# A change to a kernel

A Trainium2 kernel in raw Bass. Each change is traced through the code before it is run; then its result is given, and at the end why.

## The inputs

From the reference program:

~~~python
kernel_name = 'mk_hybrid_d1_jaxref_r8_807b40'
~~~

The reference program's inputs, by name, type and shape:

~~~text
L0_attn_a_x: float32 [2, 2048, 128]
L0_attn_a_w_qkv: float32 [128, 3072]
L0_attn_a_w_conv: float32 [16, 1, 13, 1]
L0_attn_a_w_fc: float32 [1024, 128]
L0_attn_a_b_fc: float32 [128]
L0_attn_b_W_attn: float32 [128, 384]
L0_attn_b_b_attn: float32 [384]
L0_attn_b_W_proj: float32 [128, 128]
L0_attn_b_b_proj: float32 [128]
L0_ffn_w_gate: float32 [352, 128]
L0_ffn_w_up: float32 [352, 128]
L0_ffn_w_down: float32 [128, 352]
~~~

## The kernel

This version passes the check below. Parts that the changes do not touch are left out, as marked.

~~~python
from contextlib import ExitStack
import concourse.bass as bass
from concourse import mybir
F32 = mybir.dt.float32
BF16 = mybir.dt.bfloat16
ALU = mybir.AluOpType
ACT = mybir.ActivationFunctionType
AX = mybir.AxisListType.X
P = 128
B, N = 2, 2048
NT = N // P
TILES = B * NT
H, DH, M = 16, 64, 32
SEG = N // M
HM = H * M
KW = 13
HALO = KW // 2
WO = 114
WI = WO + 2 * HALO
NW = 3
GRP = NW * WO
NG = -(-N // GRP)
NPAD = NG * GRP + 2 * HALO
HG = 4
U = HG * B
CH = H * DH // P
ITERS = 6
F = 352
FK = (P, P, F - 2 * P)
BLK = 16
PN = TILES // 2
QN = TILES // 4
FILL = 4
HB, D = 16, 8
QD = 4
QW = QD * P
RG = 4
HR = HB // RG
VW = D + HR * D
RND = 4194304.0
RND_MIN = RND * (1.0 + 2.0 ** -7)
GATE_BANK, X_BANK, T_BANK, OUT_BANK = 0, 7, 5, 5
FRONT_A, FRONT_B, SCORE_BANK, STATE_BANK, NUM_BANK = 7, 0, 1, 5, 6
ATT_FILL = {13: -4, 19: -3, 25: -2, 31: -1}
LIN_FILL = {27: -4, 28: -3, 29: -2, 31: -1}
TIE = 1.0 - 2.0 ** -23
SQ = (RND / 6.0) ** 0.5
def build(nc, x_d, wqkv_d, wqkvT_d, band_d, wfc_d, bfc_d, wattn_d, battn_d, wproj_d, bproj_d,
          wg_d, wu_d, wd_d, eye_d, scaled_eye_d, tri_d, blockmask_d, headones_d, rowhead_d, valid_d, centre_d, out_d):
    with ExitStack() as ctx:
        def sb(name, shape, dt=F32):
            return ctx.enter_context(nc.sbuf_tensor(name, shape, dt))
        class Signals(dict):
            def __missing__(self, name):
                self[name] = ctx.enter_context(nc.semaphore(name))
                return self[name]
        s = Signals()
        def need(eng, name, value):
            if not (isinstance(value, int) and value <= 0):
                eng.wait_ge(s[name], value)
        X = sb("X", [P, TILES, P])
# ... lines 62 to 69 left out
        def part(n):
            used[0] += n
            return arena[:, used[0] - n:used[0]]
        AT = arena[:, :].rearrange("p (g n) -> p g n", g=HG)
        XN = part(TILES * P).rearrange("p (t c) -> p t c", c=P)
# ... lines 75 to 79 left out
        XNT = xnt[:, :].rearrange("p (b n) -> p b n", b=B)
# ... lines 81 to 122 left out
        NWT = 6 * P + F
# ... lines 124 to 131 left out
        xblk = sb("xblk", [P, 3, QD * P // BLK])
        hblk = [sb("hblk0", [P, 3, 2 * F // BLK]), sb("hblk1", [P, 3, 2 * F // BLK])]
# ... lines 134 to 152 left out
        state, ynT = ([part(P) for _ in range(2)] for _ in range(2))
        qbd = [t[:, :].rearrange("p (h t) -> p h t", t=QW) for t in (wqkv, sb("qbd1", [P, HR * QW]))]
        vbd = [t[:, 0:QD * HB * VW].rearrange("p (k n) -> p k n", k=QD) for t in (early0, early1)]
        ps = ctx.enter_context(nc.psum_tensor("ps", [P, 8, 512], F32))
        psf = ps[:, :, :].rearrange("p a b -> p (a b)")
        def banks(k, n, width):
            return psf[:, k * 512:(k + n) * 512].rearrange("p (u n) -> p u n", n=width)
        def ffn_tiles(p, n):
            return p * TILES + n
        def ffn_pairs(p, n):
            return p * PN + n
        def ffn_quads(p, n):
            return p * QN + n
        def x_bank(q):
            return T_BANK if q > 0 else GATE_BANK
        def up_banks(r):
            return ps[:, 1 + 2 * (r % 2):3 + 2 * (r % 2), 0:F]
        def lin_states(n):
            return n - n // NT if n > 0 else 0
        block = ctx.enter_context(nc.Block())
        @block.sync
        def _(sp):
            xv = x_d.rearrange("b (t p) c -> p (b t) c", p=P)
            for q in range(TILES // QD):
                sp.dma_start(X[:, q * QD:(q + 1) * QD, :], xv[:, q * QD:(q + 1) * QD, :]).then_inc(s[f"x_loaded{q}"], 16)
            sp.wait_ge(s["wn_zeroed"], 1)
            for j, w in enumerate((wg_d, wu_d)):
                sp.dma_start(wn[:, 3 * j * P:(3 * j + 2) * P].rearrange("p (c n) -> p c n", n=P),
                             w[0:2 * P, :].rearrange("(c p) n -> p c n", p=P)).then_inc(s["ffn_loaded"], 16)
                sp.dma_start(wn[0:FK[2], (3 * j + 2) * P:(3 * j + 3) * P], w[2 * P:F, :]).then_inc(s["ffn_loaded"], 16)
            sp.dma_start(wn[:, 6 * P:NWT], wd_d).then_inc(s["ffn_loaded"], 16)
            for t, d in ((eye, eye_d), (kI, scaled_eye_d), (valid, valid_d), (tri, tri_d), (blockmask, blockmask_d),
# ... lines 185 to 194 left out
                sp.dma_start(bias_qk[:, k:k + 1], battn_d[k * P:(k + 1) * P].rearrange("(p a) -> p a", a=1)).then_inc(s["b_loaded"], 16)
            sp.dma_start(bias_v[:, :], battn_d[2 * P:3 * P].rearrange("(a n) -> a n", a=1).to_broadcast([P, P])).then_inc(s["b_loaded"], 16)
            sp.dma_start(wproj[:, :], wproj_d).then_inc(s["b_loaded"], 16)
            sp.dma_start(bproj[:, :], bproj_d.rearrange("(a n) -> a n", a=1).to_broadcast([P, P])).then_inc(s["b_loaded"], 16)
            ov = out_d.rearrange("b (t p) c -> p (b t) c", p=P)
            for k in range(QN):
                sp.wait_ge(s["f_x_done"], ffn_pairs(1, 2 * k + 2))
                sp.dma_start(ov[:, QD * k:QD * (k + 1), :], X[:, QD * k:QD * (k + 1), :]).then_inc(s["stored"], 16)
            sp.wait_ge(s["stored"], 16 * QN)
        @block.gpsimd
        def _(g):
            tt = nc.gpsimd.tensor_tensor
            def blocks(t):
                return t.rearrange("p (k j) -> p k j", j=BLK)
            def ffn(p):
                def scales(name, b, n):
                    g.wait_ge(s[name + "_absmax"], n)
                    nc.gpsimd.tensor_scalar(out=b[:, 2, :], in0=b[:, 0, :], scalar1=1.0 / 6.0, scalar2=1e-12, op0=ALU.mult,
                                            op1=ALU.max).then_inc(s[name + "_scale"], 1)
                def quantise_x(q):
                    n = ffn_quads(p, q)
                    g.wait_ge(s["fx_moved"], n + 1)
                    need(g, "fx_quant", n)
                    tt(out=xgrid, in0=xmoved, in1=xoff[:, :], op=ALU.subtract).then_inc(s["fx_grid"], 1)
                    g.wait_ge(s["fx_grid"], n + 1)
                    need(g, "fx_T", n)
                    tt(out=blocks(xquant.rearrange("p k c -> p (k c)")), in0=blocks(xgrid),
                       in1=xblk[:, 2, :].unsqueeze(2).broadcast_to([P, QD * P // BLK, BLK]), op=ALU.mult).then_inc(s["fx_quant"], 1)
                def quantise_h(r):
                    n, k = ffn_pairs(p, r), r % 2
                    g.wait_ge(s["fh_moved"], n + 1)
                    need(g, "fh_quant", n)
                    tt(out=hgrid, in0=hmoved[k], in1=hoff[k][:, :], op=ALU.subtract).then_inc(s["fh_grid"], 1)
                    g.wait_ge(s["fh_grid"], n + 1)
                    need(g, "fh_T", n - 1)
                    tt(out=blocks(hquant[k].rearrange("p k n -> p (k n)")), in0=blocks(hgrid),
                       in1=hblk[k][:, 2, :].unsqueeze(2).broadcast_to([P, 2 * F // BLK, BLK]), op=ALU.mult).then_inc(s["fh_quant"], 1)
                def residual(r):
                    g.wait_ge(s["f_down_copied"], ffn_pairs(p, r + 1))
                    tt(out=X[:, 2 * r:2 * r + 2, :], in0=X[:, 2 * r:2 * r + 2, :], in1=down[r % 2],
                       op=ALU.add).then_inc(s["f_x_done"], 1)
                def step(r):
                    q = (r + FILL) // 2
                    if r % 2 == 0 and q < QN:
                        need(g, "fx_quant", ffn_quads(p, q))
                        scales("fx", xblk, ffn_quads(p, q + 1))
                    if 0 <= r < PN:
                        need(g, "fh_quant", ffn_pairs(p, r - 1))
                        scales("fh", hblk[r % 2], ffn_pairs(p, r + 1))
                    if 0 <= r - 1 < PN:
                        quantise_h(r - 1)
                    if r % 2 and q < QN:
                        quantise_x(q)
                    if p == 0 and 0 <= r - 3 < PN:
                        residual(r - 3)
                    if p == 0 and r >= 6 and r % 2 == 0:
                        layernorm_moments(2, (r - 6) // 2)
                return step
            g.memset(wn, 0.0).then_inc(s["wn_zeroed"], 1)
            for b in range(B):
                g.memset(XNT[:, b, 0:HALO], 0.0)
                g.memset(XNT[:, b, HALO + N:NPAD], 0.0)
            for k, c in enumerate((1e-5, -0.5, -1.0, RND * 4.0 / 3.0)):
                g.memset(lnc[:, k:k + 1], c)
# ... lines 259 to 264 left out
            def layernorm_moments(p, q):
                g.wait_ge(s["stats_done"], p * TILES + (q + 1) * QD)
                tiles = slice(q * QD, (q + 1) * QD)
                def const(k):
                    return lnc[:, k:k + 1].broadcast_to([P, QD])
                steps = ((0, mv[:, tiles, 1], const(0), ALU.add), (1, ln[:, 0, tiles], const(1), ALU.pow),
                         (2, mv[:, tiles, 0], const(2), ALU.mult), (3, ln[:, 2, tiles], ln[:, 1, tiles], ALU.mult))
                for k, (o, i0, i1, op) in enumerate(steps):
                    if k in (1, 3):
                        g.wait_ge(s["moment_step"], p * TILES + q * QD + k)
                    tt(out=ln[:, o, tiles], in0=i0, in1=i1, op=op).then_inc(s["moment_step"], 1)
# ... lines 276 to 280 left out
            tt(out=blocks(wq), in0=blocks(wn), in1=blk[:, 2, :].unsqueeze(2).broadcast_to([P, NWT // BLK, BLK]),
               op=ALU.mult).then_inc(s["w_quant"], 1)
            g.wait_ge(s["a_loaded"], 16 * 5)
            g.wait_ge(s["consts_loaded"], 16 * 8)
# ... lines 285 to 293 left out
            def lin_norm(q):
                g.wait_ge(s["moment_step"], 2 * TILES + (q + 1) * QD)
                need(g, "lin_xT_done", q)
                for k in range(QD):
                    t = q * QD + k
                    last = nc.gpsimd.tensor_scalar(out=xb[:, k, :], in0=X[:, t, :], scalar1=rstd[:, t:t + 1],
                                                   scalar2=shift[:, t:t + 1], op0=ALU.mult, op1=ALU.add)
                last.then_inc(s["lin_xb_done"], 1)
                g.wait_ge(s["lin_xb_done"], q + 1)
                tt(out=X[:, q * QD:(q + 1) * QD, :], in0=X[:, q * QD:(q + 1) * QD, :],
                   in1=bproj[:, :].unsqueeze(1).broadcast_to([P, QD, P]), op=ALU.add).then_inc(s["lin_bias_added"], 1)
            def lin_cap(q, t, ready, done):
                g.wait_ge(s[ready], q + 1)
                nc.gpsimd.tensor_scalar(out=t, in0=t, scalar1=1.0, scalar2=0.0, op0=ALU.min, op1=ALU.max).then_inc(s[done], 1)
            def lin_qk(q):
                g.wait_ge(s["lin_kcum_done"], q + 1)
                need(g, "lin_den_done", q)
                tt(out=qk, in0=phq[q % 2], in1=kcum[q % 2], op=ALU.mult).then_inc(s["lin_qk_done"], 1)
            def lin_select(n):
                g.wait_ge(s["lin_raw_copied"], n + 1)
                need(g, "lin_num_done", n - 1)
                nc.gpsimd.affine_select(out=masked[n % 2][:, 8:16, :], in_=raw.rearrange("p (h t) -> p h t", t=P),
                                        pattern=[[0, 8], [1, P]], compare_op=ALU.is_ge, fill=0.0, base=0,
                                        channel_multiplier=-1).then_inc(s["lin_masked_pool"], 1)
# ... lines 318 to 356 left out
        def _(a):
            act = nc.scalar.activation
            def held(name, value):
                a.wait_ge(s[name], value)
                a.nop(nofuse=True)
# ... lines 362 to 397 left out
            def att3_exp(n, b):
                held("s3_max", n + 1)
                act(P3, psf[:, 0:N], ACT.Exp, bias=m3[:, 0, b:b + 1],
                    accum_out=m3[:, 1, b:b + 1]).then_inc(s["s3_exp"], 1)
            def att3_copies(n):
                for k in (1, 3):
                    held("p3T_done", 4 * n + k + 1)
                    act(P3T[:, 4 * k:4 * k + 4, :], banks(5, 1, P), ACT.Copy).then_inc(s["p3T_copied_act"], 1)
            def att3_value(n, b, hg):
                held("av_done", n + 1)
                held("s3_recip", n + 1)
                act(y3[:, bass.ds(2 * hg + b, 1), :], ps[:, 6, 0:P].unsqueeze(1), ACT.Copy,
                    scale=m3[:, 2, b:b + 1]).then_inc(s["y3_done"], 1)
            def stage_g3(hg):
                act(g3s[:, :, :], G3[:, :, bass.ds(hg * P, P)], ACT.Copy).then_inc(s["g3_staged"], 1)
# ... lines 413 to 432 left out
            def att1_stage(b, i):
                act(xw[:, :], xnt[:, bass.ds(i * GRP + b * NPAD, GRP + 2 * HALO)], ACT.Copy).then_inc(s["xw_staged"], 1)
            def att1_exp(n):
                for w in range(NW):
                    held("s1_shifted", NW * n + w + 1)
                    act(S1v[:, w, :], S1v[:, w, :], ACT.Exp).then_inc(s["s1_exp"], 1)
            def att1_copy(n):
                held("conv_done", n + 1)
                act(AT[:, :, bass.ds(n * GRP, GRP)], ps[:, 4:8, 0:GRP], ACT.Copy).then_inc(s["conv_copied"], 1)
# ... lines 442 to 455 left out
            def ffn(p):
                def normalise(q):
                    n = ffn_quads(p, q)
                    a.wait_ge(s["moment_step"], (p + p + 1) * TILES + (q + 1) * QD)
                    need(a, "fx_moved", n)
                    for k in range(QD):
                        t = q * QD + k
                        last = act(ps[:, X_BANK, k * P:(k + 1) * P], X[:, t, :], ACT.Identity, scale=rstd[:, t:t + 1],
                                   bias=shift[:, t:t + 1])
                    last.then_inc(s["fx_norm"], 1)
                def xT_copy(q):
                    n = ffn_quads(p, q)
                    a.wait_ge(s["fx_T"], n + 1)
                    need(a, "f_up", ffn_tiles(p, (q - 1) * QD))
                    act(xT[q % 2], ps[:, x_bank(q), :].rearrange("p (k c) -> p k c", k=QD), ACT.Copy).then_inc(s["fx_T_copied"], 1)
                def silu(t):
                    n = ffn_tiles(p, t)
                    a.wait_ge(s["f_gate"], n + 1)
                    need(a, "f_h", n - 1)
                    act(sil[t % 2], ps[:, GATE_BANK, 0:F], ACT.Silu).then_inc(s["f_silu"], 1)
                def hT_copy(r):
                    n = ffn_pairs(p, r)
                    need(a, "f_down", n - 1)
                    for k in range(2):
                        a.wait_ge(s["fh_T"], 2 * n + k + 1)
                        act(hT[r % 2][:, k, :, :], ps[:, T_BANK + k, 0:3 * P].rearrange("p (c n) -> p c n", c=3),
                            ACT.Copy).then_inc(s["fh_T_copied"], 1)
                def down_copy(r):
                    n = ffn_pairs(p, r)
                    a.wait_ge(s["f_down"], n + 1)
                    need(a, "f_x_done", n - 1)
                    act(down[r % 2], ps[:, T_BANK + 1, 0:2 * P].rearrange("p (k c) -> p k c", k=2), ACT.Copy).then_inc(s["f_down_copied"], 1)
                def offset_x(q):
                    n = ffn_quads(p, q)
                    a.wait_ge(s["fx_ratio"], n + 1)
                    need(a, "fx_grid", n)
                    act(xoff[:, :], ps[:, X_BANK, :], ACT.Abs, scale=RND).then_inc(s["fx_abs"], 1)
                def offset_h(r):
                    n = ffn_pairs(p, r)
                    a.wait_ge(s["fh_ratio"], n + 1)
                    need(a, "fh_grid", n - 1)
                    act(hoff[r % 2][:, :].rearrange("p (k n) -> p k n", k=2), up_banks(r), ACT.Abs, scale=RND).then_inc(s["fh_abs"], 1)
                def step(r):
                    q = (r + FILL) // 2
                    if r == -FILL:
                        normalise(0)
                    if 0 <= r - 2 < PN:
                        hT_copy(r - 2)
                    if 0 <= r + 1 < PN:
                        silu(2 * r + 2)
                    if 0 <= r - 2 < PN and p == 0:
                        down_copy(r - 2)
                    if r % 2 == 0 and 0 < q <= QN:
                        xT_copy(q - 1)
                    if 0 <= r + 1 < PN:
                        silu(2 * r + 3)
                    if 0 <= r < PN:
                        offset_h(r)
                    if r % 2 == 0 and q < QN:
                        offset_x(q)
                    if r % 2 and q + 1 < QN:
                        normalise(q + 1)
                return step
            step0, step1 = ffn(0), ffn(1)
            def lin_xbT(q):
                a.wait_ge(s["lin_xT_done"], q + 1)
                need(a, "lin_v_done", q)
                act(xbT, ps[:, FRONT_A, :], ACT.Copy).then_inc(s["lin_xbT_copied"], 1)
            def lin_exps(q):
                a.wait_ge(s["lin_q_done"], q + 1)
                need(a, "lin_phq_done", q)
                act(eq, ps[:, FRONT_B, :], ACT.Exp, bias=bias_qk[:, 0:1]).then_inc(s["lin_eq_done"], 1)
                a.wait_ge(s["lin_k_done"], q + 1)
                need(a, "lin_phk_done", q)
                act(ek, ps[:, FRONT_A, :], ACT.Exp, bias=bias_qk[:, 1:2]).then_inc(s["lin_ek_done"], 1)
            def lin_pk(q):
                a.wait_ge(s["lin_pkT_done"], q + 1)
                need(a, "lin_state_added", lin_states((q - 1) * QD))
                act(pk[q % 2], ps[:, FRONT_A, :].rearrange("p (k c) -> p k c", c=P), ACT.Copy).then_inc(s["lin_pk_copied"], 1)
            def lin_spread(q):
                a.wait_ge(s["lin_rden_done"], q + 1)
                need(a, "lin_rdenT_done", q)
                act(rdenB.rearrange("p (k h i) -> p k h i", k=QD, i=D), rden.unsqueeze(3).broadcast_to([P, QD, HB, D]),
                    ACT.Copy).then_inc(s["lin_rden_spread"], 1)
            def lin_raw(n):
                a.wait_ge(s["lin_s23_done"], n + 1)
                need(a, "lin_masked_pool", n)
                act(raw.rearrange("p (a n) -> p a n", a=2), ps[:, SCORE_BANK + 2:SCORE_BANK + 4, :], ACT.Copy).then_inc(s["lin_raw_copied"], 1)
            def lin_yT(n):
                a.wait_ge(s["lin_num_done"], n + 1)
                need(a, "lin_proj_done", n - 1)
                act(ynT[n % 2], ps[:, NUM_BANK, 0:P], ACT.Copy).then_inc(s["lin_yT_copied"], 1)
# ... lines 548 to 562 left out
            for n in range(TILES):
# ... lines 564 to 576 left out
                if n in LIN_FILL:
                    if LIN_FILL[n] == -FILL:
                        a.wait_ge(s["lin_qn_done"], QN)
                    step1(LIN_FILL[n])
            for r in range(PN + 3):
                step1(r)
        @block.vector
        def _(v):
            tt, ts, stt = nc.vector.tensor_tensor, nc.vector.tensor_scalar, nc.vector.scalar_tensor_tensor
            reduce, copy, recip = nc.vector.tensor_reduce, nc.vector.tensor_copy, nc.vector.reciprocal
            def tile_stats(p, t):
                nc.vector.bn_stats(out=stats[:, t, :], in_=X[:, t, :]).then_inc(s["stats_raw"], 1)
                v.wait_ge(s["stats_raw"], p * TILES + t + 1)
                nc.vector.bn_aggr(out=mv[:, t, :], in_=stats[:, t, :]).then_inc(s["stats_done"], 1)
            def normalise_quad(q):
                v.wait_ge(s["moment_step"], (q + 1) * QD)
                for t in range(q * QD, (q + 1) * QD):
                    ts(out=XN[:, t, :], in0=X[:, t, :], scalar1=rstd[:, t:t + 1], scalar2=shift[:, t:t + 1],
                       op0=ALU.mult, op1=ALU.add).then_inc(s["xn_done"], 1)
            for q in range(TILES // QD):
                v.wait_ge(s[f"x_loaded{q}"], 16)
# ... lines 598 to 603 left out
            def by_block(t):
                return t.rearrange("p (k j) -> p k j", j=BLK)
            reduce(out=blk[:, 0, :], in_=by_block(wn), axis=AX, op=ALU.max, apply_absolute_value=True).then_inc(s["w_chain"], 1)
            v.wait_ge(s["w_chain"], 1)
            ts(out=blk[:, 2, :], in0=blk[:, 0, :], scalar1=1.0 / 6.0, scalar2=1e-12, op0=ALU.mult,
               op1=ALU.max).then_inc(s["w_chain"], 1)
            v.wait_ge(s["w_chain"], 2)
            recip(out=blk[:, 1, :], in_=blk[:, 2, :]).then_inc(s["w_chain"], 1)
            v.wait_ge(s["w_chain"], 3)
            stt(out=by_block(kv), in0=by_block(wn), scalar=TIE, in1=blk[:, 1, :].unsqueeze(2).broadcast_to([P, NWT // BLK, BLK]),
                op0=ALU.mult, op1=ALU.mult).then_inc(s["w_chain"], 1)
            v.wait_ge(s["w_abs"], 1)
            ts(out=offset[:, :], in0=offset[:, :], scalar1=RND_MIN, scalar2=None, op0=ALU.max).then_inc(s["w_chain"], 1)
            v.wait_ge(s["w_chain"], 5)
            tt(out=prod, in0=kv, in1=offset[:, :], op=ALU.add).then_inc(s["w_chain"], 1)
            for b in range(B):
                v.wait_ge(s["xnT_copied"], NT // 4 * (b + 1))
                reduce(out=xl[:, b, :], in_=XNT[:, b, HALO:HALO + N].rearrange("p (m l) -> p m l", l=SEG),
                       axis=AX, op=ALU.add).then_inc(s["landmark_sums"], 1)
            v.wait_ge(s["sim2_done"], 1)
            for c in range(4):
# ... lines 625 to 627 left out
            v.wait_ge(s["sim2_copied"], 1)
            reduce(out=a2s[:, 0, :], in_=a2[:, :, :], axis=AX, op=ALU.max).then_inc(s["a2_chain"], 1)
            v.wait_ge(s["a2_chain"], 1)
            tt(out=a2[:, :, :], in0=a2[:, :, :], in1=a2s[:, 0, :].unsqueeze(2).broadcast_to([P, U, M]),
               op=ALU.subtract).then_inc(s["a2_shifted"], 1)
            v.wait_ge(s["a2_exp"], 1)
            reduce(out=a2s[:, 1, :], in_=a2[:, :, :], axis=AX, op=ALU.add).then_inc(s["a2_chain"], 1)
            v.wait_ge(s["a2_chain"], 2)
            recip(out=a2s[:, 2, :], in_=a2s[:, 1, :]).then_inc(s["a2_chain"], 1)
            v.wait_ge(s["a2_chain"], 3)
            tt(out=a2[:, :, :], in0=a2[:, :, :], in1=a2s[:, 2, :].unsqueeze(2).broadcast_to([P, U, M]),
               op=ALU.mult).then_inc(s["a2_chain"], 1)
            v.wait_ge(s["a2_chain"], 4)
            v.wait_ge(s["filled"], 1)
            for c in range(4):
                last = copy(out=a_bd[32 * c:32 * c + 32, :, 32 * c:32 * c + 32], in_=a2[32 * c:32 * c + 32, :, :])
            last.then_inc(s["abd_done"], 1)
            reduce(out=a2s[:, 3, :], in_=a2[:, :, :], axis=AX, op=ALU.add).then_inc(s["a2_chain"], 1)
            v.wait_ge(s["a2_chain"], 5)
            reduce(out=small[:, 0:1], in_=a2s[:, 3, :], axis=AX, op=ALU.max).then_inc(s["a2_chain"], 1)
            v.wait_ge(s["aT_copied"], 1)
            reduce(out=a2s[:, 4, :], in_=aT_bd, axis=AX, op=ALU.add).then_inc(s["a2_chain"], 1)
            v.wait_ge(s["a2_chain"], 7)
            reduce(out=small[:, 1:2], in_=a2s[:, 4, :], axis=AX, op=ALU.max).then_inc(s["sums_done"], 1)
            v.wait_ge(s["sums_rows_done"], 1)
            reduce(out=row[:, 0:2], in_=ps[0:1, 6, 0:2 * P].rearrange("p (k n) -> p k n", n=P), axis=AX,
                   op=ALU.max).then_inc(s["a2_chain"], 1)
            v.wait_ge(s["a2_chain"], 8)
            tt(out=row[:, 2:3], in0=row[:, 0:1], in1=row[:, 1:2], op=ALU.mult).then_inc(s["a2_chain"], 1)
            v.wait_ge(s["a2_chain"], 9)
            recip(out=row[:, 3:4], in_=row[:, 2:3]).then_inc(s["norm_done"], 1)
# ... lines 659 to 661 left out
            ts(out=z, in0=aT_bd, scalar1=small[:, 2:3], scalar2=None, op0=ALU.mult)
            ts(out=zT[:, :, :], in0=a_bd, scalar1=small[:, 2:3], scalar2=None, op0=ALU.mult).then_inc(s["z0_done"], 1)
            with v.Fori(0, ITERS) as i:
                for hf in range(2):
# ... lines 666 to 673 left out
                for hf in range(2):
                    v.wait_ge(s["zT_done"], 2 * i + hf + 1)
                    ts(out=zT[:, 4 * hf:4 * hf + 4, :], in0=banks(6 + hf, 1, P), scalar1=0.25, scalar2=None,
                       op0=ALU.mult).then_inc(s["zT_copied"], 1)
            def att3_max(n, b):
                v.wait_ge(s["s3_done"], n + 1)
                reduce(out=m3[:, 0, b:b + 1], in_=psf[:, 0:N], axis=AX, op=ALU.max, negate=True).then_inc(s["s3_max"], 1)
            def att3_copies(n, b):
                for k in (0, 2):
                    v.wait_ge(s["p3T_done"], 4 * n + k + 1)
                    ts(out=P3T[:, 4 * k:4 * k + 4, :], in0=banks(4, 1, P), scalar1=1.0, scalar2=None,
                       op0=ALU.mult).then_inc(s["p3T_copied_dve"], 1)
                v.wait_ge(s["s3_exp"], n + 1)
                recip(out=m3[:, 2, b:b + 1], in_=m3[:, 1, b:b + 1]).then_inc(s["s3_recip"], 1)
# ... lines 688 to 696 left out
            def att1(n, i):
                v.wait_ge(s["s1_done"], n + 1)
                reduce(out=r1[:, 0, :], in_=psf[0:WI, 0:NW * HM].rearrange("p (k m) -> p k m", m=M), axis=AX,
                       op=ALU.max).then_inc(s["s1_max"], 1)
                v.wait_ge(s["s1_max"], n + 1)
                def heads(t):
                    return t.rearrange("p (h m) -> p h m", m=M)
                def spread(k, w):
                    return r1[:, k, w * H:(w + 1) * H].unsqueeze(2).broadcast_to([WI, H, M])
# ... lines 706 to 715 left out
                tt(out=r1[:, 3, :].rearrange("p (w h) -> p w h", h=H),
                   in0=r1[:, 2, :].rearrange("p (w h) -> p w h", h=H),
                   in1=valid[:, bass.ds(i * NW, NW)].unsqueeze(2).broadcast_to([WI, NW, H]),
                   op=ALU.mult).then_inc(s["s1_scale"], 1)
                v.wait_ge(s["s1_scale"], n + 1)
                need(v, "conv_done", n)
                for w in range(NW):
                    tt(out=heads(A1v[:, w, :]), in0=heads(S1v[:, w, :]), in1=spread(3, w),
                       op=ALU.mult).then_inc(s["a1_done"], 1)
            for b in range(B):
                att1(b * NG, 0)
                with v.Fori(1, NG) as i:
                    att1(i + b * NG, i)
            def att_out(n):
                v.wait_ge(s["att_out_done"], n + 1)
                tt(out=X[:, n, :], in0=ps[:, OUT_BANK + n % 2, 0:P], in1=X[:, n, :], op=ALU.add).then_inc(s["att_x_done"], 1)
            def ffn(p):
                def pair(t):
                    return t.rearrange("p (k n) -> p k n", k=2)
                def blocks(t):
                    return t.rearrange("p k (b j) -> p k b j", j=BLK)
                def inverse(name, b, n):
                    v.wait_ge(s[name + "_scale"], n + 1)
                    recip(out=b[:, 1, :], in_=b[:, 2, :]).then_inc(s[name + "_inverse"], 1)
                def x_blocks():
                    return ps[:, X_BANK:X_BANK + 1, :]
                def absmax_x(q):
                    n = ffn_quads(p, q)
                    v.wait_ge(s["fx_norm"], n + 1)
                    reduce(out=xblk[:, 0, :].unsqueeze(1), in_=blocks(x_blocks()), axis=AX, op=ALU.max,
                           apply_absolute_value=True).then_inc(s["fx_absmax"], 1)
                def ratio_x(q):
                    n = ffn_quads(p, q)
                    inverse("fx", xblk, n)
                    v.wait_ge(s["fx_inverse"], n + 1)
                    stt(out=blocks(x_blocks()), in0=blocks(x_blocks()), scalar=TIE,
                        in1=xblk[:, 1, :].unsqueeze(1).unsqueeze(3).broadcast_to([P, 1, QD * P // BLK, BLK]), op0=ALU.mult,
                        op1=ALU.mult).then_inc(s["fx_ratio"], 1)
                def clamp(name, off, n):
                    v.wait_ge(s[name + "_abs"], n + 1)
                    ts(out=off[:, :], in0=off[:, :], scalar1=RND_MIN, scalar2=None, op0=ALU.max).then_inc(s[name + "_offset"], 1)
                def move_x(q):
                    n = ffn_quads(p, q)
                    clamp("fx", xoff, n)
                    v.wait_ge(s["fx_offset"], n + 1)
                    need(v, "fx_grid", n)
                    tt(out=xmoved, in0=ps[:, X_BANK, :], in1=xoff[:, :], op=ALU.add).then_inc(s["fx_moved"], 1)
                def gated(t):
                    n = ffn_tiles(p, t)
                    v.wait_ge(s["f_silu"], n + 1)
                    v.wait_ge(s["f_up"], n + 1)
                    up = up_banks(t // 2)[:, t % 2, :]
                    tt(out=up, in0=up, in1=sil[t % 2], op=ALU.mult).then_inc(s["f_h"], 1)
                def absmax_h(r):
                    v.wait_ge(s["f_h"], ffn_tiles(p, 2 * r + 2))
                    reduce(out=pair(hblk[r % 2][:, 0, :]), in_=blocks(up_banks(r)), axis=AX, op=ALU.max,
                           apply_absolute_value=True).then_inc(s["fh_absmax"], 1)
                def ratio_h(r):
                    n = ffn_pairs(p, r)
                    v.wait_ge(s["fh_inverse"], n + 1)
                    stt(out=blocks(up_banks(r)), in0=blocks(up_banks(r)), scalar=TIE,
                        in1=pair(hblk[r % 2][:, 1, :]).unsqueeze(3).broadcast_to([P, 2, F // BLK, BLK]), op0=ALU.mult,
                        op1=ALU.mult).then_inc(s["fh_ratio"], 1)
                def move_h(r):
                    n = ffn_pairs(p, r)
                    clamp("fh", hoff[r % 2], n)
                    v.wait_ge(s["fh_offset"], n + 1)
                    need(v, "fh_grid", n - 1)
                    tt(out=pair(hmoved[r % 2]), in0=up_banks(r), in1=pair(hoff[r % 2][:, :]), op=ALU.add).then_inc(s["fh_moved"], 1)
                def residual(r):
                    v.wait_ge(s["f_down"], ffn_pairs(p, r + 1))
                    tt(out=X[:, 2 * r:2 * r + 2, :], in0=ps[:, T_BANK + 1, 0:2 * P].rearrange("p (k c) -> p k c", k=2),
                       in1=X[:, 2 * r:2 * r + 2, :], op=ALU.add).then_inc(s["f_x_done"], 1)
                def step(r):
                    q = (r + FILL) // 2
                    if 0 <= r < PN:
                        gated(2 * r)
                        gated(2 * r + 1)
                        absmax_h(r)
                    if r % 2 == 0 and q < QN:
                        absmax_x(q)
                    if r % 2 and q < QN:
                        move_x(q)
                    if p == 1 and 0 <= r - 2 < PN:
                        residual(r - 2)
                    if 0 <= r < PN:
                        inverse("fh", hblk[r % 2], ffn_pairs(p, r))
                        ratio_h(r)
                    if r % 2 == 0 and q < QN:
                        ratio_x(q)
                    if p == 0 and 0 <= r - 4 < PN:
                        v.wait_ge(s["f_x_done"], ffn_pairs(p, r - 3))
                        tile_stats(2, 2 * r - 8)
                        tile_stats(2, 2 * r - 7)
                    if 0 <= r < PN:
                        move_h(r)
                return step
            step0, step1 = ffn(0), ffn(1)
            def lin_phi(q):
                v.wait_ge(s["lin_eq_capped"], q + 1)
                need(v, "lin_qk_done", q - 1)
                stt(out=phq[q % 2], in0=ps[:, FRONT_B, :], scalar=bias_qk[:, 2:3], in1=eq, op0=ALU.add,
                    op1=ALU.max).then_inc(s["lin_phq_done"], 1)
                v.wait_ge(s["lin_ek_capped"], q + 1)
                need(v, "lin_s23_done", (q - 1) * QD)
                stt(out=phk[q % 2], in0=ps[:, FRONT_A, :], scalar=bias_qk[:, 3:4], in1=ek, op0=ALU.add,
                    op1=ALU.max).then_inc(s["lin_phk_done"], 1)
            def lin_scan(q):
                v.wait_ge(s["lin_phk_done"], q + 1)
                need(v, "lin_qk_done", q - 1)
                fresh = q % (NT // QD) == 0
                if not fresh:
                    v.wait_ge(s["lin_kcum_done"], q)
                nc.vector.tensor_tensor_scan(out=kcum[q % 2], data0=one[:, 0:1].broadcast_to([P, QW]), data1=phk[q % 2],
                                             initial=0.0 if fresh else kcum[1 - q % 2][:, QW - 1:QW], op0=ALU.mult,
                                             op1=ALU.add).then_inc(s["lin_kcum_done"], 1)
            def lin_v(q):
                v.wait_ge(s["lin_v_done"], q + 1)
                need(v, "lin_num_done", (q - 1) * QD)
                need(v, "lin_state_added", lin_states((q - 1) * QD))
                tt(out=vbd[q % 2].rearrange("p k (h w) -> p k h w", w=VW)[:, :, :, 0:D],
                   in0=ps[:, FRONT_B, :].rearrange("p (k h j) -> p k h j", k=QD, j=D),
                   in1=bias_v[:, :].rearrange("p (h j) -> p h j", j=D).unsqueeze(1).broadcast_to([P, QD, HB, D]),
                   op=ALU.add).then_inc(s["lin_v_copied"], 1)
            def lin_den(q):
                v.wait_ge(s["lin_den_done"], q + 1)
                ts(out=den, in0=ps[:, FRONT_B, 0:QD * HB].rearrange("p (k h) -> p k h", h=HB), scalar1=1e-6, scalar2=None,
                   op0=ALU.add).then_inc(s["lin_den_copied"], 1)
                v.wait_ge(s["lin_den_copied"], q + 1)
                need(v, "lin_rden_spread", q)
                recip(out=rden, in_=den).then_inc(s["lin_rden_done"], 1)
            def lin_qbd(q):
                v.wait_ge(s["lin_rdenT_done"], q + 1)
                need(v, "lin_num_done", (q - 1) * QD)
                tt(out=qn[q % 2], in0=ps[:, FRONT_A, :], in1=phq[q % 2], op=ALU.mult).then_inc(s["lin_qn_done"], 1)
                v.wait_ge(s["lin_qn_done"], q + 1)
                for h in range(HR):
                    last = ts(out=qbd[q % 2][:, h, :], in0=qn[q % 2], scalar1=rowhead[:, h:h + 1], scalar2=None, op0=ALU.mult)
                last.then_inc(s["lin_qbd_done"], 1)
            def lin_mask(n):
                v.wait_ge(s["lin_s01_done"], n + 1)
                need(v, "lin_num_done", n - 1)
                tt(out=masked[n % 2][:, 0:8, :], in0=psf[:, SCORE_BANK * QW:(SCORE_BANK + 2) * QW].rearrange("p (h t) -> p h t", t=P),
                   in1=tri[:, :].unsqueeze(1).broadcast_to([P, 8, P]), op=ALU.mult).then_inc(s["lin_masked_dve"], 1)
            def lin_state(n):
                v.wait_ge(s["lin_state_added"], lin_states(n + 1))
                need(v, "lin_num_done", n)
                tt(out=state[(n + 1) % 2], in0=ps[:, STATE_BANK, 0:P], in1=blockmask[:, :], op=ALU.mult).then_inc(s["lin_state_copied"], 1)
            def lin_out(n):
                v.wait_ge(s["lin_proj_done"], n + 1)
                v.wait_ge(s["lin_bias_added"], n // QD + 1)
                tt(out=X[:, n, :], in0=ps[:, NUM_BANK, 0:P], in1=X[:, n, :], op=ALU.add).then_inc(s["lin_x_done"], 1)
            def lin_stats(n):
                v.wait_ge(s["lin_x_done"], n + 1)
                tile_stats(3, n)
            v.wait_ge(s["b_loaded"], 16 * 6)
            v.wait_ge(s["vbd_zeroed"], 2)
            ts(out=bias_qk[:, 2:4], in0=bias_qk[:, 0:2], scalar1=1.0, scalar2=None, op0=ALU.add).then_inc(s["lin_bias_qk"], 1)
            v.wait_ge(s["lin_bias_qk"], 1)
            v.wait_ge(s["bfc_added"], 1)
# ... lines 876 to 922 left out
        def _(pe):
# ... lines 924 to 981 left out
            def product(bank, lhsT, rhs, hf, name):
                for u in range(4):
                    last = mm(banks(bank + hf, 1, P)[:, u, :], lhsT[:, 4 * hf + u, :], rhs[:, 4 * hf + u, :],
                              start=True, stop=True)
                last.then_inc(s[name], 1)
# ... lines 987 to 1005 left out
            def att3_scores(n, b, hg):
                pe.wait_ge(s["g3_staged"], hg + 1)
                for k in range(4):
                    last = mm(ps[:, k, :], g3s[:, b, :], XNT[:, b, HALO + 512 * k:HALO + 512 * (k + 1)], start=True, stop=True)
                last.then_inc(s["s3_done"], 1)
            def att3_transposes(n):
                pe.wait_ge(s["s3_exp"], n + 1)
                for k in range(4):
                    need(pe, "p3T_copied_act" if k % 2 else "p3T_copied_dve", 2 * n + k // 2)
                    for t in range(4):
                        last = tp(banks(4 + k % 2, 1, P)[:, t, :], P3[:, (4 * k + t) * P:(4 * k + t + 1) * P], eye[:, :])
                    last.then_inc(s["p3T_done"], 1)
            def att3_values(n, b):
                pe.wait_ge(s["p3T_copied_dve"], 2 * n + 2)
                pe.wait_ge(s["p3T_copied_act"], 2 * n + 2)
                need(pe, "y3_done", n)
                for t in range(NT):
                    last = mm(ps[:, 6, 0:P], P3T[:, t, :], XN[:, b * NT + t, :], start=(t == 0), stop=(t == NT - 1))
                last.then_inc(s["av_done"], 1)
            def att3_pair(n, hg, last=False):
                att3_transposes(n)
                att3_scores(n + 1, 1, hg)
                att3_values(n, 0)
                att3_transposes(n + 1)
                if not last:
                    att3_scores(n + 2, 0, hg + 1)
                att3_values(n + 1, 1)
# ... lines 1033 to 1054 left out
            def att1_scores(n, b):
                pe.wait_ge(s["xw_staged"], n + 1)
                need(pe, "s1_shifted", NW * n)
                for w in range(NW):
                    last = mm(ps[0:WI, w, :], xw[:, w * WO:w * WO + WI], G1[:, b, :], start=True, stop=True)
                last.then_inc(s["s1_done"], 1)
            def att1_conv(n):
                pe.wait_ge(s["a1_done"], NW * n + NW)
                need(pe, "conv_copied", n)
                for w in range(NW):
                    for g in range(HG):
                        for c in range(4):
                            h = 4 * g + c
                            last = mm(ps[32 * c:32 * c + 32, 4 + g, w * WO:(w + 1) * WO], A1v[:, w, h * M:(h + 1) * M],
                                      band[:, h, :], start=True, stop=True)
                last.then_inc(s["conv_done"], 1)
# ... lines 1071 to 1079 left out
            def att_out(n):
                b, t = divmod(n, NT)
                need(pe, "att_x_done", n - 1)
                for g in range(HG):
                    last = mm(ps[:, OUT_BANK + n % 2, 0:P], AT[:, g, b * NG * GRP + t * P:b * NG * GRP + (t + 1) * P], W3[:, B * g + b, :],
                              start=(g == 0), stop=(g == HG - 1))
                last.then_inc(s["att_out_done"], 1)
            def ffn(p):
                def x_transposes(q, r):
                    n = ffn_quads(p, q)
                    pe.wait_ge(s["fx_quant"], n + 1)
                    need(pe, "fh_T_copied", 2 * ffn_pairs(p, min(max(r - 1, 0), PN)))
                    for k in range(QD):
                        last = tp(ps[:, x_bank(q), k * P:(k + 1) * P], xquant[:, k, :], eye[:, :])
                    last.then_inc(s["fx_T"], 1)
                def gate_up(t):
                    n, r = ffn_tiles(p, t), t // 2
                    pe.wait_ge(s["fx_T_copied"], ffn_quads(p, t // QD + 1))
                    need(pe, "f_silu", n)
                    x = xT[t // QD % 2][:, t % QD, :]
                    mm(ps[:, GATE_BANK, 0:F], x, wguT[:, 0:F], start=True, stop=True).then_inc(s["f_gate"], 1)
                    need(pe, "fh_moved", ffn_pairs(p, max(r - 1, 0)))
                    mm(up_banks(r)[:, t % 2, :], x, wguT[:, F:2 * F], start=True, stop=True).then_inc(s["f_up"], 1)
                def h_transposes(r):
                    n = ffn_pairs(p, r)
                    pe.wait_ge(s["fh_quant"], n + 1)
                    need(pe, "fx_T_copied", ffn_quads(p, min((r + 5) // 2, QN)))
                    need(pe, "fh_T_copied", 2 * n)
                    for k in range(2):
                        if k == 1:
                            need(pe, "f_x_done" if p else "f_down_copied", n)
                        for c in range(3):
                            last = tp(ps[0:FK[c], T_BANK + k, c * P:(c + 1) * P], hquant[r % 2][:, k, c * P:c * P + FK[c]], eye[:, :])
                        last.then_inc(s["fh_T"], 1)
                def down_mms(r):
                    n = ffn_pairs(p, r)
                    pe.wait_ge(s["fh_T_copied"], 2 * n + 2)
                    for k in range(2):
                        for c in range(3):
                            last = mm(ps[:, T_BANK + 1, k * P:(k + 1) * P], hT[r % 2][0:FK[c], k, c, :], wdT[0:FK[c], c, :],
                                      start=(c == 0), stop=(c == 2))
                    last.then_inc(s["f_down"], 1)
                def step(r):
                    q = (r + FILL) // 2
                    if 0 <= r + 1 < PN:
                        gate_up(2 * r + 2)
                    if 0 <= r - 2 < PN:
                        down_mms(r - 2)
                    if r % 2 == 0 and 0 < q <= QN:
                        x_transposes(q - 1, r)
                    if 0 <= r + 1 < PN:
                        gate_up(2 * r + 3)
                    if 0 <= r - 1 < PN:
                        h_transposes(r - 1)
                return step
            step0, step1 = ffn(0), ffn(1)
            def lin_transposes(q):
                pe.wait_ge(s["lin_xb_done"], q + 1)
                need(pe, "lin_qn_done", q)
                for k in range(QD):
                    last = tp(ps[:, FRONT_A, k * P:(k + 1) * P], xb[:, k, :], eye[:, :])
                last.then_inc(s["lin_xT_done"], 1)
            def lin_qk_mms(q):
                pe.wait_ge(s["lin_xbT_copied"], q + 1)
                need(pe, "lin_den_copied", q)
                mm(ps[:, FRONT_B, :], wattn[:, 0:P], xbT, start=True, stop=True).then_inc(s["lin_q_done"], 1)
                mm(ps[:, FRONT_A, :], wattn[:, P:2 * P], xbT, start=True, stop=True).then_inc(s["lin_k_done"], 1)
            def lin_v_mms(q):
                pe.wait_ge(s["lin_phq_done"], q + 1)
                for k in range(QD):
                    last = mm(ps[:, FRONT_B, k * P:(k + 1) * P], xbT[:, k * P:(k + 1) * P], wattn[:, 2 * P:3 * P], start=True, stop=True)
                last.then_inc(s["lin_v_done"], 1)
                pe.wait_ge(s["lin_phk_done"], q + 1)
                for k in range(QD):
                    last = tp(ps[:, FRONT_A, k * P:(k + 1) * P], phk[q % 2][:, k * P:(k + 1) * P], eye[:, :])
                last.then_inc(s["lin_pkT_done"], 1)
            def lin_den_mms(q):
                pe.wait_ge(s["lin_qk_done"], q + 1)
                pe.wait_ge(s["lin_v_copied"], q + 1)
                for k in range(QD):
                    last = mm(ps[:, FRONT_B, k * HB:(k + 1) * HB], qk[:, k * P:(k + 1) * P], headones[:, :], start=True, stop=True)
                last.then_inc(s["lin_den_done"], 1)
            def lin_rdenT(q):
                pe.wait_ge(s["lin_rden_spread"], q + 1)
                pe.wait_ge(s["lin_pk_copied"], q + 1)
                for k in range(QD):
                    last = tp(ps[:, FRONT_A, k * P:(k + 1) * P], rdenB[:, k * P:(k + 1) * P], eye[:, :])
                last.then_inc(s["lin_rdenT_done"], 1)
            def lin_scores(n):
                q, k = divmod(n, QD)
                pe.wait_ge(s["lin_qbd_done"], q + 1)
                need(pe, "lin_masked_dve", n)
                for r in range(RG):
                    if r == 2:
                        need(pe, "lin_raw_copied", n)
                    last = mm(ps[:, SCORE_BANK + r, :].rearrange("p (h t) -> p h t", t=P), phk[q % 2][32 * r:32 * r + 32, k * P:(k + 1) * P],
                              qbd[q % 2][32 * r:32 * r + 32, :, k * P:(k + 1) * P], start=True, stop=True)
                    if r == 1:
                        last.then_inc(s["lin_s01_done"], 1)
                last.then_inc(s["lin_s23_done"], 1)
# ... lines 1180 to 1195 left out
            def lin_state_mm(n):
                q, k = divmod(n, QD)
                pe.wait_ge(s["lin_pk_copied"], q + 1)
                need(pe, "lin_state_copied", lin_states(n))
                mm(ps[:, STATE_BANK, 0:P], pk[q % 2][:, k, :], vbd[q % 2][:, k, :].rearrange("p (h w) -> p h w", w=VW)[:, :, 0:D],
                   start=n % NT == 0, stop=True, skip_group_check=True).then_inc(s["lin_state_added"], 1)
            def lin_proj(n):
                pe.wait_ge(s["lin_yT_copied"], n + 1)
                mm(ps[:, NUM_BANK, 0:P], ynT[n % 2], wproj[:, :], start=True, stop=True).then_inc(s["lin_proj_done"], 1)
# ... lines 1205 to 1210 left out
            for r in range(PN + 3):
# ... lines 1212 to 1214 left out
                if r == 13:
                    pe.wait_ge(s["fx_moved"], ffn_quads(0, QN))
                    lin_transposes(0)
                if r == 14:
# ... lines 1219 to 1224 left out
                if r == 17:
                    lin_rdenT(0)
            pe.wait_ge(s["fh_moved"], ffn_pairs(0, PN))
            lin_scores(0)
            lin_transposes(1)
            pe.wait_ge(s["f_down_copied"], PN)
            for n in range(TILES):
                q, phase = (n + 1) // QD + 1, (n + 1) % QD
# ... lines 1233 to 1255 left out
_OUT = (B, N, P)
def kernel(**inputs):
# ... lines 1258 to 1271 left out
    rowhead = np.tile(np.kron(np.eye(HR), np.ones((D, 1))), (RG, 1))
# ... lines 1273 to 1284 left out
    args = {f"{k}_d": nc.dram_tensor(f"in_{k}", a.shape, mybir.dt.from_np(a.dtype), kind="ExternalInput").ap()
            for k, a in arrays.items()}
    out = nc.dram_tensor("out", _OUT, F32, kind="ExternalOutput").ap()
# ... lines 1288 to 1291 left out
~~~

## The check

Each version is built for the chip and then run in the instruction-level simulator with its race detector on. The run must end, and the outputs must be finite and agree with the reference within bounds. A version can fail by a data race, a semaphore race, a deadlock, NaN or inf, wrong values, a read of memory that it has not written, or a refusal by the build. The simulator fills memory that was never written with NaN and refuses most reads of bytes that still belong to an earlier tile.

## Change 1, to the kernel above

~~~diff
--- before.py
+++ after.py
@@ -165,8 +165,8 @@
             return p * QN + n
         def x_bank(q):
             return T_BANK if q > 0 else GATE_BANK
-        def up_banks(r):
-            return ps[:, 1 + 2 * (r % 2):3 + 2 * (r % 2), 0:F]
+        def up_banks(r, start=0, width=F):
+            return ps[:, 1 + 2 * (r % 2):3 + 2 * (r % 2), start:start + width]
         def lin_states(n):
             return n - n // NT if n > 0 else 0
         block = ctx.enter_context(nc.Block())
@@ -207,10 +207,6 @@
             def blocks(t):
                 return t.rearrange("p (k j) -> p k j", j=BLK)
             def ffn(p):
-                def scales(name, b, n):
-                    g.wait_ge(s[name + "_absmax"], n)
-                    nc.gpsimd.tensor_scalar(out=b[:, 2, :], in0=b[:, 0, :], scalar1=1.0 / 6.0, scalar2=1e-12, op0=ALU.mult,
-                                            op1=ALU.max).then_inc(s[name + "_scale"], 1)
                 def quantise_x(q):
                     n = ffn_quads(p, q)
                     g.wait_ge(s["fx_moved"], n + 1)
@@ -235,12 +231,6 @@
                        op=ALU.add).then_inc(s["f_x_done"], 1)
                 def step(r):
                     q = (r + FILL) // 2
-                    if r % 2 == 0 and q < QN:
-                        need(g, "fx_quant", ffn_quads(p, q))
-                        scales("fx", xblk, ffn_quads(p, q + 1))
-                    if 0 <= r < PN:
-                        need(g, "fh_quant", ffn_pairs(p, r - 1))
-                        scales("fh", hblk[r % 2], ffn_pairs(p, r + 1))
                     if 0 <= r - 1 < PN:
                         quantise_h(r - 1)
                     if r % 2 and q < QN:
@@ -734,19 +724,27 @@
                     return t.rearrange("p (k n) -> p k n", k=2)
                 def blocks(t):
                     return t.rearrange("p k (b j) -> p k b j", j=BLK)
-                def inverse(name, b, n):
+                def inverse(name, b, largest, n, free):
+                    v.wait_ge(s[name + "_absmax"], n + 1)
+                    need(v, name + "_quant", free)
+                    ts(out=b[:, 2, :], in0=largest, scalar1=1.0 / 6.0, scalar2=1e-12, op0=ALU.mult,
+                       op1=ALU.max).then_inc(s[name + "_scale"], 1)
                     v.wait_ge(s[name + "_scale"], n + 1)
                     recip(out=b[:, 1, :], in_=b[:, 2, :]).then_inc(s[name + "_inverse"], 1)
+                def largest_x(q):
+                    r = 2 * q - FILL
+                    return up_banks(r, F, QD * P // BLK)[:, 1, :] if r >= 0 else xblk[:, 0, :]
+                def largest_h(r):
+                    return up_banks(r, F, 2 * F // BLK)[:, 0, :]
                 def x_blocks():
                     return ps[:, X_BANK:X_BANK + 1, :]
                 def absmax_x(q):
                     n = ffn_quads(p, q)
                     v.wait_ge(s["fx_norm"], n + 1)
-                    reduce(out=xblk[:, 0, :].unsqueeze(1), in_=blocks(x_blocks()), axis=AX, op=ALU.max,
+                    reduce(out=largest_x(q).unsqueeze(1), in_=blocks(x_blocks()), axis=AX, op=ALU.max,
                            apply_absolute_value=True).then_inc(s["fx_absmax"], 1)
                 def ratio_x(q):
                     n = ffn_quads(p, q)
-                    inverse("fx", xblk, n)
                     v.wait_ge(s["fx_inverse"], n + 1)
                     stt(out=blocks(x_blocks()), in0=blocks(x_blocks()), scalar=TIE,
                         in1=xblk[:, 1, :].unsqueeze(1).unsqueeze(3).broadcast_to([P, 1, QD * P // BLK, BLK]), op0=ALU.mult,
@@ -768,7 +766,7 @@
                     tt(out=up, in0=up, in1=sil[t % 2], op=ALU.mult).then_inc(s["f_h"], 1)
                 def absmax_h(r):
                     v.wait_ge(s["f_h"], ffn_tiles(p, 2 * r + 2))
-                    reduce(out=pair(hblk[r % 2][:, 0, :]), in_=blocks(up_banks(r)), axis=AX, op=ALU.max,
+                    reduce(out=pair(largest_h(r)), in_=blocks(up_banks(r)), axis=AX, op=ALU.max,
                            apply_absolute_value=True).then_inc(s["fh_absmax"], 1)
                 def ratio_h(r):
                     n = ffn_pairs(p, r)
@@ -790,6 +788,9 @@
                     q = (r + FILL) // 2
                     if 0 <= r < PN:
                         gated(2 * r)
+                    if 0 <= r - 1 < PN:
+                        move_h(r - 1)
+                    if 0 <= r < PN:
                         gated(2 * r + 1)
                         absmax_h(r)
                     if r % 2 == 0 and q < QN:
@@ -799,7 +800,10 @@
                     if p == 1 and 0 <= r - 2 < PN:
                         residual(r - 2)
                     if 0 <= r < PN:
-                        inverse("fh", hblk[r % 2], ffn_pairs(p, r))
+                        inverse("fh", hblk[r % 2], largest_h(r), ffn_pairs(p, r), ffn_pairs(p, r - 1))
+                    if r % 2 == 0 and q < QN:
+                        inverse("fx", xblk, largest_x(q), ffn_quads(p, q), ffn_quads(p, q))
+                    if 0 <= r < PN:
                         ratio_h(r)
                     if r % 2 == 0 and q < QN:
                         ratio_x(q)
@@ -807,8 +811,6 @@
                         v.wait_ge(s["f_x_done"], ffn_pairs(p, r - 3))
                         tile_stats(2, 2 * r - 8)
                         tile_stats(2, 2 * r - 7)
-                    if 0 <= r < PN:
-                        move_h(r)
                 return step
             step0, step1 = ffn(0), ffn(1)
             def lin_phi(q):
@@ -1121,10 +1123,10 @@
                     last.then_inc(s["f_down"], 1)
                 def step(r):
                     q = (r + FILL) // 2
+                    if 0 <= r - 2 < PN:
+                        down_mms(r - 2)
                     if 0 <= r + 1 < PN:
                         gate_up(2 * r + 2)
-                    if 0 <= r - 2 < PN:
-                        down_mms(r - 2)
                     if r % 2 == 0 and 0 < q <= QN:
                         x_transposes(q - 1, r)
                     if 0 <= r + 1 < PN:
~~~

### Trace

1. The diff, in order.
- `up_banks` gains `start` and `width`; its default still gives columns 0:352 of banks 1,2 (even r) or 3,4 (odd r).
- Pool loses `scales` and its waits on `fx_absmax`, `fh_absmax`, `fx_quant` and `fh_quant`.
- DVE `inverse` gains those waits and the `ts` into `b[:, 2, :]`.
- `largest_x` and `largest_h` name spare PSUM columns; both `absmax` reduces write there.
- `ratio_x` loses its call of `inverse`, and the DVE `step` calls it before `ratio_h`.
- `move_h(r)` leaves the end of step r and runs as `move_h(r - 1)` after `gated(2 * r)`.
- PE `down_mms(r - 2)` goes ahead of `gate_up(2 * r + 2)`.

2. Shapes and space. PN = 16, QN = 8, F = 352. `largest_h` has width 2*352/16 = 44, so columns 352:396 of bank 1 or 3. `largest_x` has width 512/16 = 32, so columns 352:384 of the second bank of the pair. Its r = 2q-4 is always even, so that is bank 2. All stays under 512 columns. `pair(largest_h(r))` is [P,2,22], against input [P,2,22,16]; the x output is [P,1,32] against [P,1,32,16]. The `ts` goes [P,44] to `hblk[..][:, 2, :]`, also 44 wide, or 32 to 32 for `xblk`. No SBUF growth.

3. Operand legality. The writes to PSUM are fp32 by VectorE, which the Trainium skill's PSUM page allows (4-byte dtypes). Each reduce and `ts` has one PSUM tensor input. The old scaling sat on Pool, which cannot reach PSUM; the new one sits on DVE. Legal.

4. Are the new columns written before they are read? For q = 0, 1 (r = -4, -2) `largest_x` is `xblk[:, 0, :]` and the reduce writes it. For q = 2 (r = 0) the reduce writes bank 2, columns 352:384, and `inverse` waits `fx_absmax` >= n+1 before its `ts`. For h, `fh_absmax` >= n+1 does the same. Could a matmul with `start=True` spoil them? It clears bits, not data, and VectorE writes ignore the bits. The only later matmul in those banks is that of pair r+2, taken up in step 6.

5. Does DVE's write into bank 2 at step r collide with PE or ACT? `absmax_h(r)` runs before `absmax_x(q)` and waits `f_h` >= 2r+2 (plus the pass offset); each `f_h` followed an `f_up`, so both matmuls of pair r are complete. PE meanwhile writes pair r+1: for r = 0, banks 3,4. ACT's only access to banks 1,2 is `offset_h(r)`, behind `fh_ratio`. In the new order both `inverse` calls precede `ratio_h(r)`. The `ts` reading bank 2 has signalled `fx_scale`, which the DVE waits on, before `ratio_h` starts. After it, `ratio_x` touches bank 7 and `xblk[:, 1, :]` only. In the next step `gated(2)` and `gated(3)` use banks 3,4 while ACT may read 1,2. No pair is left unordered.

6. When may PE overwrite banks 1,2 again? Pair 2 is issued in PE step 1: `need(pe, "fh_moved", ffn_pairs(p, max(r - 1, 0)))` with r = 2 gives 1, so `move_h(0)` must be complete. That is now in DVE step 1, after the awaited `ts` of both scalings in step 0. The delay does not loosen this wait.

7. Can the delayed move deadlock? At step r = 5: PE's `gate_up(12)` needs `fh_moved` 5, that is `move_h(4)`, which DVE runs in step 5 after `gated(10)`. `gated(10)` needs `f_up` and `f_silu` of tile 10, produced in step 4 of PE and ACT. `move_h(4)` needs `offset_h(4)`, in ACT step 4, behind `ratio_h(4)` of DVE step 4. It also needs `fh_grid` 4, from Pool's `quantise_h(3)` in Pool step 4, which needs `move_h(3)` in DVE step 4. None points forward.

8. ACT at step 5: `silu(12)` needs `f_gate` 13, issued ahead of PE's `fh_moved` wait, and `f_h` >= 11, that is `gated(10)`. `silu(13)` needs `f_h` 12 from `gated(11)` and the gate matmul of `gate_up(13)`, released by `move_h(4)`. `offset_h(5)` follows `ratio_h(5)`. At r = 0 the move is skipped; at r = 16 the move of pair 15 runs, and Pool `quantise_h(15)` and PE `h_transposes(15)` follow in step 16.

9. The new DVE waits. In step r, `inverse("fh", ...)` needs `fh_quant` >= r-1, meaning `quantise_h(r-2)` from Pool step r-1, exactly the last reader of `hblk[r % 2][:, 2, :]`. That one depends on `move_h(r-2)` in DVE step r-1 and on `fh_T` of pair r-3 from PE step r-2. For x at r = 4 (q = 4), `fx_quant` >= 4 is `quantise_x(3)` in Pool step 3, behind `move_x(3)` in DVE step 3 and `fx_T` of quad 2 from PE step 2. Pass 1 starts at `fx_quant` 8 and `fh_quant` 15, both reached by pass 0. No cycle.

10. Do Pool's readers still see the scales without the removed block? `quantise_x` waits `fx_moved`, and `quantise_h` waits `fh_moved`. Each is incremented by a DVE instruction later than the awaited `fx_scale` or `fh_scale`, so the chain orders write before read. Each semaphore involved has one incrementing engine, now DVE throughout, at rising values.

11. `down_mms` first. It waits `fh_T_copied` >= 2n+2, and ACT's `hT_copy(r - 2)` precedes `silu(2 * r + 2)`, so PE is not stuck ahead of a gate ACT needs. Bank 6: the previous down result was drained before `h_transposes(r-2)` k = 1 by `f_down_copied` or `f_x_done`. In pass 1, `residual(r - 2)` gets `f_down` from the head of PE step r. Orders hold.

12. The seam to the linear attention. PE has `pe.wait_ge(s["fh_moved"], ffn_pairs(0, PN))` before `lin_scores(0)`, so banks 3,4 are protected after `move_h(15)`. Pass 1's r < 0 steps, run beside scores in banks 1 to 4, keep the x maxima in `xblk`. Does DVE reach step 16? `residual` at p = 1 needs r = 17 and `tile_stats` at p = 0 needs r = 19, so its loops must go that far. The DVE main loop and its lin calls between steps 15 and 16 are left out; no fault can be rested on them.

13. Numerics are the same products and maxima in fp32, only on DVE, so the values should hold.

14. Weighing: no fault follows from the printed lines. The riskiest new access is the x maximum in bank 2, shared with ACT's `offset_h`; calling `inverse("fx", ...)` ahead of `ratio_h(r)` and the `fh_moved` wait in `gate_up` close it. The remaining doubt is the unseen interleaving around r = 15, 16. A pass is expected.

Verdict before the run: it passes the check (chance of passing: 84 in 100).

### Result

The version passed the check.

## Why change 1 passed

A near version failed with a data race:

~~~text
PsumBankConflict: PSUM bank conflict (core 0): Activation READ(ps) and the earlier DVE READ(ps) both use PSUM bank 2, partitions 0-31, and nothing orders them: the earlier instruction is DVE instruction #468 and engine Activation is only synchronized with DVE instructions through #467.
[cut]
~~~

From that version to this one:

~~~diff
--- before.py
+++ after.py
@@ -746,5 +746,4 @@
                 def ratio_x(q):
                     n = ffn_quads(p, q)
-                    inverse("fx", xblk, largest_x(q), n, n)
                     v.wait_ge(s["fx_inverse"], n + 1)
                     stt(out=blocks(x_blocks()), in0=blocks(x_blocks()), scalar=TIE,
@@ -803,4 +802,7 @@
                     if 0 <= r < PN:
                         inverse("fh", hblk[r % 2], largest_h(r), ffn_pairs(p, r), ffn_pairs(p, r - 1))
+                    if r % 2 == 0 and q < QN:
+                        inverse("fx", xblk, largest_x(q), ffn_quads(p, q), ffn_quads(p, q))
+                    if 0 <= r < PN:
                         ratio_h(r)
                     if r % 2 == 0 and q < QN:
~~~

The fragile place is the new x maximum in bank 2. For even r from 0 to 10, `largest_x` takes columns 352:384 of the second of the two banks that `offset_h(r)` reads. `offset_h` starts once `fh_ratio` arrives from `ratio_h(r)`, so DVE must finish reading bank 2 before `ratio_h` signals. This version calls `inverse("fx", ...)` before `ratio_h(r)`. Inside it, `v.wait_ge(s[name + "_scale"], n + 1)` makes DVE wait for its own `ts` before it goes on. `fh_ratio` therefore covers that read.

The near version called `inverse` inside `ratio_x`, after `ratio_h`. The message says Activation is synchronized with DVE only through #467, while #468 reads bank 2. Likely #467 is the `stt` of `ratio_h`, #468 the `ts` on `largest_x`, and the Activation read that of `offset_h`. Disjoint columns and two reads do not help: the rule, from the Trainium skill's PSUM page, is that two engines on one bank and quadrant at once collide, reads against reads included. The message applies it too.

In the kernel before the change, the maximum stood in SBUF `xblk` and Pool scaled it, so DVE had no such PSUM read. The later bank 2 read, `move_h`, waits for `fh_abs` in `clamp`.

On a chip. No chip run of this version is shown, and a pass in the simulator leaves that open.

The trace in hindsight. The forecast was right. Step 5 decided it: both `inverse` calls precede `ratio_h(r)`, and the wait on `fx_scale` completes the `ts` read first.

Step 3 is too wide in "Each reduce and `ts` has one PSUM tensor input": for q = 0 and 1 the x `ts` reads `xblk[:, 0, :]` in SBUF, so it has none, and the operands stay legal.

Step 4 is false in "The only later matmul in those banks is that of pair r+2": after pairs 14 and 15 of pass 0, `lin_scores(0)` writes banks 1 to 4, held back by the `fh_moved` wait that step 12 names.

Step 7 is false in "It also needs `fh_grid` 4, from Pool's `quantise_h(3)`". The code has `need(v, "fh_grid", n - 1)`, so `move_h(4)` needs 3, from `quantise_h(2)` in Pool step 3.

Step 9 is false in "`fh_T` of pair r-3 from PE step r-2". `quantise_h(r-2)` waits for the value r-3, and each pair adds two: at r = 9 the value 6 is met by pair 2.

Step 12 left DVE's unseen main loop open; the pass settles in the simulator that it completes.

To carry over. When a statistic moves into spare columns of a PSUM bank, list every other engine's access to that bank, reads included, and check that the last access to the statistic is complete before the semaphore that releases the other engine.
